# A change to a kernel

A Trainium2 kernel in raw Bass. Each change is traced through the code before it is run; then its result is given, and at the end why.

## The kernel

This version passes the check below. Parts that the changes do not touch are left out, as marked.

~~~python
from contextlib import ExitStack
import numpy as np
import concourse.bass as bass
from concourse import mybir
F32 = mybir.dt.float32
BF16 = mybir.dt.bfloat16
I32 = mybir.dt.int32
U32 = mybir.dt.uint32
ALU = mybir.AluOpType
ACT = mybir.ActivationFunctionType
AXX = mybir.AxisListType.X
P = 128
# ... lines 13 to 15 left out
PAD_DST = 4095.0
class Steps:
    def __init__(self, eng, sem, per, t):
        self.eng, self.sem, self.per, self.t, self.k = eng, sem, per, t, 0
# ... lines 20 to 25 left out
def build_gnn(nc, x, src, dst, edge_type, edge_weight, w_self, w_neigh, gcn_w1, gcn_b1, gcn_w2,
              gcn_b2, hop_w, hop_b, rel_w0, rel_b0, rel_w1, rel_b1, out):
    N, D = x.shape
    E = src.shape[0]
    HID = gcn_w1.shape[1]
    REL = rel_w0.shape[0]
    TILES = -(-N // P)
    LAST = N - (TILES - 1) * P
    NPAD = TILES * P
    CHUNKS = -(-E // P)
    QUAD = 4
    QUADS = CHUNKS // QUAD
    VISITS = QUADS + TILES - 1
    KB = D // P
    BUCKETS = TILES + 1
    QP, QB = 104, 4
    F = QB * P
    GRING = 32
# ... lines 44 to 47 left out
    BOUNDS = P - 1
    TSHIFT = 7
    assert QP * QB == CHUNKS and CHUNKS % GRING == 0 and GRING == 2 * STAGE
    assert D == 256 and HID == P and E < CHUNKS * P and 1 << TSHIFT == P
    LOADED = [(lo, min(lo + 8, TILES - 1)) for lo in range(0, TILES - 1, 8)] + [(TILES - 1, TILES)]
    NORMED = LOADED[:-2] + [(LOADED[-2][0], TILES)]
    TAIL = E - (CHUNKS - 1) * P
    BCK = TILES + 1
    SLOTS = P * TILES * BCK
    HALF = 13
# ... lines 58 to 63 stand in the diff
    def groups_until(h):
        return (h // 2) * PER_TILE + (h % 2) * len(GROUPS[0])
# ... lines 66 to 71 left out
    with ExitStack() as ctx:
        def sb(name, shape, dt=F32):
            return ctx.enter_context(nc.sbuf_tensor(name, shape, dt))
        def psum(name, shape):
            return ctx.enter_context(nc.psum_tensor(name, shape, F32))
        def sem(name):
            return ctx.enter_context(nc.semaphore(name))
# ... lines 79 to 81 left out
        sorted_dram = dram("edges_sorted", (CHUNKS * P, 4))
# ... lines 83 to 87 left out
        t_sb = sb("t_sb", [P, TILES * D])
        gathered = sb("gathered", [P, GRING * D])
        stream = sb("stream", [P, 2, TILES * P])
        onehot = sb("onehot", [P, 2 * QUAD, P])
        iota = sb("iota", [P, P])
        tilebase = sb("tilebase", [P, BUCKETS])
        edges = sb("edges", [P, CHUNKS, 4])
        recs = sb("recs", [P, RECS, BCK, 4])
        local = sb("local", [P, 2, 2, BCK])
        pos_u = sb("pos_u", [P, CHUNKS], U32)
# ... lines 98 to 104 stand in the diff
        hdinv = sb("hdinv", [P, TILES])
        ident = sb("ident", [P, P])
        lower = sb("lower", [P, P])
        ones = sb("ones", [P, P])
        eps = sb("eps", [P, 1])
        wself_t = sb("wself_t", [P, KB, D])
        wneigh_t = sb("wneigh_t", [P, KB, D])
        hopw_t = sb("hopw_t", [P, KB, D])
# ... lines 113 to 130 left out
        drops = sb("drops", [P, 8])
        flag = sb("flag", [P, 1], I32)
# ... lines 133 to 163 stand in the diff
        c_block = t_sb[:, LANE:2 * LANE]
# ... lines 165 to 174 left out
        tot, base, totals = (scratch(32)[:, 0:BUCKETS] for _ in range(3))
        ends = [scratch(32 + BUCKETS) for _ in range(2)]
        agg = [psum("agg0", [P, 512]), psum("agg1", [P, 512])]
        turn_ps = psum("turn_ps", [P, 2 * KB, P])
# ... lines 179 to 187 stand in the diff
        s_x = sem("x_loaded")
        s_edge = sem("edges_loaded")
        s_w = sem("weights_loaded")
        s_wrel = [sem("rel_w0_loaded"), sem("rel_w1_loaded")]
        s_fill = sem("memory_filled")
# ... lines 193 to 211 stand in the diff
        s_scat = [sem(f"quad_of_rows_moved{k}") for k in range(GQ)]
# ... lines 213 to 219 left out
        s_wt = sem("weight_turned")
        s_wtc = sem("weight_turned_copied")
# ... lines 222 to 227 left out
        s_drops = sem("drops_counted")
        s_dropmm = sem("drops_summed")
        s_flag = sem("flag_ready")
        s_sorted = sem("records_sorted")
        s_scat_stage = sem("scatter_stage_filled")
        s_bounds = sem("bounds_ready")
        s_srt = sem("sorted_reloaded")
# ... lines 235 to 244 left out
        c_stored = [sem(f"count_half_stored{j}") for j in range(2)]
# ... lines 246 to 279 left out
        sage = product + norm + second + ("square_ready", "length_ready", "degree_ready", "degree_root",
                                          "product2_ready", "product2_free")
# ... lines 282 to 359 left out
        def relation_rows(n, t):
            last = TILES - (4 if n == "hop2" else 2)
# ... lines 362 to 374 left out
        def _(sp):
            def load_x(done):
                for k, (lo, hi) in enumerate(LOADED[:-1]):
                    sp.dma_start(x_sb[:, lo * D:hi * D].rearrange("p (t d) -> p t d", d=D),
# ... lines 379 to 390 stand in the diff
            sp.dma_start(w1_sb[:], gcn_w1.rearrange("(k p) o -> p k o", p=P)).then_inc(s_w, 16)
# ... lines 392 to 396 left out
            sp.wait_ge(s_bounds, 1)
            for i in range(TILES + 1):
                if i < TILES:
                    last = sp.value_load(bounds[BOUNDS:P, i + 1:i + 2], min_val=0, max_val=QUADS - 1)
                    sp.wait_ge(scat_landed, last + 1)
# ... lines 402 to 406 left out
                if i >= 1:
                    t = i - 1
                    for part in range(2):
                        for at in range(groups_until(2 * t + part + 1))[-2:]:
                            who, done = evicted_by(at)
                            sp.wait_ge(evicted[who], done)
                        sp.dma_start(dense(w_dram, t, part), half(t, part)).then_inc(w_stored[t % 2][part], 16)
                        lo, hi = PARTS[part]
                        sp.dma_start(dense(c_dram, t, part), c_block[:, lo * P:hi * P]).then_inc(c_stored[part], 16)
# ... lines 416 to 421 left out
            sp.wait_ge(s_flag, 1)
            with sp.If(irregular(sp) > 0):
                for part in range(2):
                    sp.wait_ge(c_stored[part], 16 * TILES)
                    for k in range(2):
                        sp.wait_ge(w_stored[k][part], 16 * ((TILES + 1 - k) // 2))
                sp.wait_ge(g_clear, 1)
# ... lines 429 to 438 stand in the diff
                        if t >= 1:
# ... lines 440 to 442 left out
            for k, n in enumerate(DENSE):
                of = c_dram if n in ("gcn1", "gcn2") else w_dram
                for t in range(TILES):
                    at = TILES * (k + 1) + t
                    for part in range(2):
                        if n == "gcn1":
                            sp.wait_ge(c_stored[part], 16 * (t + 1))
# ... lines 450 to 452 left out
                        sp.dma_start(half(at, part), dense(of, t, part)).then_inc(s_stream[at % 2][part], 16)
                if n == "gcn1":
                    load_relations(rel_w0, rel_b0, s_wrel[0])
            for pi, n in enumerate(RELS):
# ... lines 457 to 460 left out
                for q in range(QUADS):
                    sp.wait_ge(s_scat[q % GQ], (q // GQ + (pi + 1) * ROUNDS + 1) * (16 * QUAD))
                    sp.sem_inc(quad_landed, 1)
# ... lines 464 to 499 stand in the diff
                    pool.indirect_dma_start(
                        recs_dram, bass.IndirectOffsetOnAxis(ap=pos_u[0:rows, c:c + 1], axis=0),
                        edges[0:rows, c, :], None).then_inc(s_scat[q % GQ], 16)
                if q >= 2:
                    pool.wait_ge(s_scat[(q - 2) % GQ], ((q - 2) // GQ + 1) * 16 * QUAD)
                    pool.sem_inc(scat_landed, 1)
            for q in range(QUADS - 2, QUADS):
                pool.wait_ge(s_scat[q % GQ], (q // GQ + 1) * 16 * QUAD)
                pool.sem_inc(scat_landed, 1)
            pool.wait_ge(s_flag, 1)
            with pool.If(irregular(pool) > 0):
                pool.wait_ge(s_sort_pos, 1)
                with pool.Fori(0, BLOCKS) as r:
                    nc.gpsimd.tensor_copy(stage_idx[:], sort_pos[:, bass.ds(r * STAGE, STAGE)]
                                          ).then_inc(s_scat_stage, 1)
                    nc.gpsimd.tensor_copy(stage_rec[:].rearrange("p (c f) -> p c f", f=4),
                                          edges[:, bass.ds(r * STAGE, STAGE), :]).then_inc(s_scat_stage, 1)
# ... lines 517 to 527 left out
            for pi, n in enumerate(RELS):
                for g in range(REL // 2):
                    pool.wait_ge(pair_stored[g], 16 * TILES * (pi + 1) + 1)
                for c in range(CHUNKS):
                    slot = c % GRING
                    if c % QUAD == 0:
                        pool.wait_ge(quad_free, pi * (QUADS - 1) + c // QUAD + 1)
                    pool.indirect_dma_start(
                        gathered[:, slot * D:(slot + 1) * D], None, tables[n],
                        bass.IndirectOffsetOnAxis(ap=idx_rel[:, c:c + 1], axis=0)
                    ).then_inc(s_scat[slot // QUAD], 16)
        @block.tensor
# ... lines 540 to 546 stand in the diff
                        pe.wait_ge(s_edgef, first + b - 1)
                    for f in range(4):
# ... lines 549 to 571 stand in the diff
                    pe.wait_ge(s_wtc, k)
                for m in range(KB):
                    for j in range(KB):
                        mm = pe.transpose(turn_ps[:, j * KB + m, :],
# ... lines 576 to 584 stand in the diff
                    mm = pe.transpose(turn_ps[:, k, :], r, ident[:])
                mm.then_inc(S[n, "rows_turned"], 1)
            def turn_normed(n, t, b):
# ... lines 588 to 592 left out
                for k in range(KB):
                    mm = pe.transpose(normed_ps[n][:, k, :], normed[:, b, k * P:(k + 1) * P], ident[:])
                mm.then_inc(S[n, "normed_turned"], 1)
            def product(to, rows_t, blocks, done):
                for k, w in enumerate(blocks):
                    mm = pe.matmul(to, rows_t[:, k, :], w, start=(k == 0), stop=(k == len(blocks) - 1))
                mm.then_inc(done, 1)
# ... lines 600 to 619 left out
            pe.sem_inc(S["sage", "product2_free"], 1)
            pe.sem_inc(S["sage", "product_free"], 1)
            pe.sem_inc(S["sage", "rows_turned"], 1)
            pe.sem_inc(S["sage", "normed_turned"], 2)
# ... lines 624 to 660 left out
            for i in range(2 * (TILES - 1) + 9):
# ... lines 662 to 670 left out
                if i % 2:
# ... lines 672 to 675 left out
                    if 0 <= (i - 7) // 2 < TILES:
                        turn_normed("sage", (i - 7) // 2, ((i - 7) // 2) % 2)
                else:
                    if 0 <= (i - 8) // 2 < TILES:
# ... lines 680 to 685 stand in the diff
                pe.sem_inc(g_acc_free, 1)
# ... lines 687 to 695 stand in the diff
                        pe.wait_ge(g_ready, 1)
                        pe.sem_clear(g_ready)
                        pe.matmul(agg[0][:, 0:2 * P], src_hot[:, 0, 0, :],
                                  pair_hot[:, 0, 0, :, :].rearrange("p k d -> p (k d)"),
                                  start=first and k == 0, stop=True, skip_group_check=True)
                        pe.matmul(agg[1][:, 0:1], pair_hot[:, 0, 0, 1, :], ones[:, 0:1], start=first and k == 0,
                                  stop=True, skip_group_check=True).then_inc(g_free, 1)
# ... lines 703 to 766 left out
            def visits_of(n):
# ... lines 768 to 770 left out
                def group(q, t, b, half_, first=False):
                    u = q + t
                    pe.wait_ge(quad_landed, q + (quads0 + 1))
                    for k in range(QUAD):
# ... lines 775 to 781 left out
                        elif k == 0 and not first:
                            mm.then_inc(quad_free, 1)
# ... lines 784 to 792 left out
            for n in RELS:
# ... lines 794 to 796 left out
                    pe.sem_inc(S[n, "rows_turned"], 1)
# ... lines 798 to 829 stand in the diff
                act.wait_ge(s_rstd, 2 * (k + 1))
# ... lines 831 to 836 stand in the diff
                act.wait_ge(S[n, "rows_turned"], count(n, t) + 2)
                nc.scalar.copy(turned[:, 0:blocks, :].rearrange("p k o -> p (k o)"),
                               turn_ps[:, 0:blocks, :].rearrange("p k o -> p (k o)")
                               ).then_inc(S[n, "turned_copied"], 1)
            def copy_normed(n, t):
                act.wait_ge(S[n, "normed_turned"], count(n, t) + 3)
                nc.scalar.copy(normed_t[:], normed_ps[n][:, 0:KB, :]).then_inc(S[n, "normed_copied"], 1)
# ... lines 844 to 977 left out
        def _(dve):
            prep = Steps(dve, s_prep, 0, 0)
            def stats(k):
                lo, hi = NORMED[k]
                for t in range(lo, hi):
                    nc.vector.bn_stats(bn_all[:, t, :], xt(t)).then_inc(s_bn, 1)
                dve.wait_ge(s_bn, hi)
                for t in range(lo, hi):
                    nc.vector.bn_aggr(mv_all[:, t, :], bn_all[:, t, :]).then_inc(s_mv, 1)
            def scales(k):
                lo, hi = NORMED[k]
                dve.wait_ge(s_std, k + 1)
                nc.vector.reciprocal(rstd_all[:, lo:hi], rstd_all[:, lo:hi]).then_inc(s_rstd, 1)
# ... lines 991 to 1086 stand in the diff
                nc.vector.bn_aggr(small[:, 0, 0:2], bnst[:]).then_inc(S[n, "var_ready"], 1)
            def norm_rows(n, step, t, rows, to):
# ... lines 1089 to 1100 left out
            def relations(n, t):
                rows, shared = relation_rows(n, t)
                for g in range(REL // 2):
# ... lines 1104 to 1106 left out
                    nc.vector.tensor_tensor(rows[:, 2 * g:2 * g + 2, :], y_ps[g][:], relb_sb[:], ALU.add
                                            ).then_inc(S[n, "y_added"], 1)
            def sage_degrees(n, t):
# ... lines 1110 to 1115 stand in the diff
                dve.sem_inc(S[n, "degree_ready"], 1)
            def sage_update(n, t):
# ... lines 1118 to 1166 left out
            def evict(h, group):
# ... lines 1168 to 1170 left out
                if group < 2:
# ... lines 1172 to 1174 left out
                    if t >= 1:
                        dve.wait_ge(c_stored[part], 16 * t)
# ... lines 1177 to 1183 left out
            for i in range(2 * (TILES - 1) + 9):
# ... lines 1185 to 1187 left out
                if i % 2 == 0:
                    if 0 <= (i - 4) // 2 < TILES:
                        sage_degrees("sage", (i - 4) // 2)
                    if 0 <= (i - 6) // 2 < TILES:
# ... lines 1192 to 1197 stand in the diff
                    if ahead and group == 1:
                        onehots(i + 1, "dst")
# ... lines 1200 to 1211 left out
            def bucket_ends(sums_):
# ... lines 1213 to 1215 left out
                for j in range(5):
# ... lines 1217 to 1224 stand in the diff
                dve.wait_ge(s_totmm, 1)
                end = bucket_ends(prod[:, 0:BUCKETS])
                prep(nc.vector.tensor_copy(totals, prod[:, 0:BUCKETS]))
# ... lines 1228 to 1232 left out
                with dve.Fori(0, BUCKETS) as t:
# ... lines 1234 to 1239 left out
                    step(nc.vector.scalar_tensor_tensor(mask, scan[1][:, 256:], base[:, bass.ds(t, 1)], mask,
                                                        ALU.add, ALU.mult))
                    step(nc.vector.tensor_tensor(pos, pos, mask, ALU.add))
                    step.close()
# ... lines 1244 to 1250 stand in the diff
                            edge = edges[:, bass.ds(q * QUAD + k, 1), :].rearrange("p c f -> p (c f)")
# ... lines 1252 to 1255 left out
                            nc.vector.tensor_scalar(pair_hot[:, 0, 0, 1, :], iota[:], tilebase[:, bass.ds(t, 1)],
                                                    edge[:, 1:2], ALU.add, ALU.is_equal).then_inc(g_cnt, 1)
                            dve.wait_ge(g_cnt, 1)
                            dve.sem_clear(g_cnt)
                            nc.vector.tensor_scalar(pair_hot[:, 0, 0, 0, :], pair_hot[:, 0, 0, 1, :], edge[:, 2:3],
                                                    None, ALU.mult).then_inc(g_ready, 1)
# ... lines 1262 to 1403 left out
~~~

## The check

Each version is built for the chip and then run in the instruction-level simulator with its race detector on. The run must end, and the outputs must be finite and agree with the reference within bounds. A version can fail by a data race, a semaphore race, a deadlock, NaN or inf, wrong values, a read of memory that it has not written, or a refusal by the build. The simulator fills memory that was never written with NaN and refuses most reads of bytes that still belong to an earlier tile.

## Change 1, to the kernel above

~~~diff
--- before.py
+++ after.py
@@ -58,6 +58,9 @@
     PARTS = ((0, HALF), (HALF, TILES))
     HALVES = 2 * TILES
     RECS = 3
+    GR = 16
+    RANKED = CHUNKS // GR
+    COLS = GR * TILES
     BANKS = 3
     GROUPS = [[list(range(a, min(a + 2, hi))) for a in range(lo, hi, 2)] for lo, hi in PARTS]
     PER_TILE = sum(len(g) for g in GROUPS)
@@ -98,7 +101,9 @@
         idx_rel = sb("idx_rel", [P, CHUNKS], U32)
         stage_idx = sb("stage_idx", [P, STAGE], U32)
         stage_rec = sb("stage_rec", [P, STAGE * 4])
-        tails = sb("tails", [P, QB, TILES])
+        carry = sb("carry", [P, 2, TILES])
+        lower_b = sb("lower_b", [P, P], BF16)
+        ones_b = sb("ones_b", [P, P], BF16)
         bounds = sb("bounds", [P, TILES + 1], I32)
         degc = sb("degc", [P, TILES])
         dinv = sb("dinv", [P, TILES, 2])
@@ -133,31 +138,26 @@
         post2n = sb("post2n", [P, D])
         flat_i = gathered[0:QP, 0:3 * F].bitcast(I32)
         flat_w = gathered[0:QP, 3 * F:4 * F]
-        flat_next = gathered[0:QP, 4 * F:5 * F].bitcast(I32)
-        flat_f = gathered[0:QP, 5 * F:9 * F]
-        flat_s = gathered[0:QP, 9 * F:13 * F]
-        place = gathered[0:QP, 9 * F:10 * F]
-        stays = gathered[0:QP, 10 * F:11 * F]
-        rank, carried, beyond, over = (gathered[0:QP, 11 * F + k * P:11 * F + (k + 1) * P] for k in range(4))
-        spill, limit = (gathered[0:QP, 12 * F + k * P:12 * F + (k + 1) * P] for k in range(2))
-        drop = gathered[0:QP, 13 * F:14 * F]
-        tile_of = gathered[0:QP, 13 * F:14 * F].bitcast(I32)
-        src_tile = gathered[0:QP, 14 * F:15 * F]
-        dst_tile = gathered[0:QP, 15 * F:16 * F]
+        flat_f = gathered[0:QP, 4 * F:7 * F]
+        tile_of = gathered[0:QP, 7 * F:9 * F].bitcast(I32)
+        flat_tile = gathered[0:QP, 9 * F:11 * F]
+        row_next = gathered[0:QP, 11 * F:11 * F + 2].bitcast(I32)
+        ended = gathered[0:QP, 11 * F + 32:11 * F + 32 + TILES]
+        drop = gathered[0:QP, 12 * F:13 * F]
+        flat_s = gathered[0:QP, 4 * F:8 * F]
         LANE = TILES * P
-        hits = t_sb[0:QP, 0:LANE]
-        runs = t_sb[0:QP, LANE:2 * LANE]
-        reset = stream[0:QP, 0, :]
-        picked = stream[0:QP, 1, :]
+        hot_src = t_sb[:, 0:CHUNKS * TILES // 2].bitcast(BF16).rearrange("p (c s) -> p c s", s=TILES)
+        picked = stream[:, 0, 0:2 * COLS].rearrange("p (k n) -> p k n", k=2)
+        number = stream[:, 1, 0:2 * GR]
+        number_i = stream[:, 1, 32:32 + 2 * GR].bitcast(I32)
+        number_l = stream[:, 1, 64:64 + 2 * GR].bitcast(I32)
+        spill = stream[:, 1, 96:96 + 2 * GR]
+        lies = stream[:, 1, 128:128 + 2 * GR]
         relw_flat = relw[:].rearrange("p k r d -> p (k r d)")
         empty = relw_flat[:, 0:TILES * BCK * 4]
         G0 = TILES * BCK * 4
-        goes_on = [relw_flat[0:QP, G0 + a:G0 + a + (QB - b) * QP]
-                   for b, a in enumerate((0, 4 * QP, 7 * QP, 9 * QP))]
-        first_diag = [relw_flat[0:QP, G0 + (10 + b) * QP:G0 + (11 + b) * QP] for b in range(QB)]
+        src_tile, first_slot, spills = (relw_flat[:, G0 + k * CHUNKS:G0 + (k + 1) * CHUNKS] for k in range(3))
         wraw = y_sb[:].rearrange("p r d -> p (r d)")
-        near_within = t_sb[:, 0:TILES * QUADS // 2].bitcast(BF16).rearrange("p (t q) -> p t q", t=TILES)
-        groups = t_sb[:, 3 * F:3 * F + TILES]
         pair_hot = gathered[:, 0:2 * 14 * 2 * P].rearrange("p (s b k d) -> p s b k d", s=2, b=14, k=2)
         src_hot = relw_flat[:, 0:2 * 14 * P].rearrange("p (s b d) -> p s b d", s=2, b=14)
         hot_sum = relw_flat[:, 2 * 14 * P:2 * 14 * P + 4 * P].rearrange("p (k d) -> p k d", k=4)
@@ -179,9 +179,10 @@
         prod = psum("prod", [P, 512])
         y_ps = [psum(f"y{g}", [P, 2, D]) for g in range(REL // 2)]
         prod2 = y_ps[0][:, 1, 0:HID]
-        row_ps = prod[0:QP, 0:QB * QP]
-        pos_ps = y_ps[2][:].rearrange("p a b -> p (a b)")
-        carry_ps = y_ps[3][:].rearrange("p a b -> p (a b)")[0:QP, 0:QB * TILES]
+        tiles_ps = [agg[k][:, 0:QB * QP] for k in range(2)]
+        rank_ps = [y_ps[2 + k][:].rearrange("p a b -> p (a b)") for k in range(2)]
+        ends_ps = prod[:, 0:TILES]
+        drops_ps = y_ps[1][:, 0, 0:1]
         built_ps = y_ps[1:]
         normed_ps = {"sage": y_ps[0][:].rearrange("p a (b c) -> p (a b) c", c=P), "hop2": turn_ps}
         normed_ps["sage2"] = normed_ps["sage"]
@@ -193,19 +194,20 @@
         s_pad = sem("padding_ready")
         s_const = sem("constants_made")
         s_prep = sem("prep_dve_steps")
+        s_src = sem("sources_loaded")
+        s_dst = sem("destinations_loaded")
+        s_next = sem("next_rows_loaded")
+        s_tile = sem("flat_tiles_ready")
+        s_tile_t = sem("flat_tiles_turned")
         s_flat = sem("flat_fields_ready")
         s_flat_t = sem("flat_fields_turned")
         s_edgef = sem("edge_fields_copied")
-        s_stays = sem("run_marks_ready")
-        s_reset = sem("run_marks_spread")
-        s_reset_free = sem("run_marks_used")
-        s_diag = sem("first_tiles_on_diagonal")
-        s_rows = sem("first_tiles_in_rows")
-        s_goes = sem("runs_compared")
-        s_tails = sem("run_tails_counted")
-        s_carry = sem("run_carries_summed")
-        s_place = sem("places_ready")
-        s_place_t = sem("places_turned")
+        s_ended = sem("row_ends_compared")
+        s_endmm = sem("row_ends_counted")
+        s_hot = sem("source_tile_onehots_ready")
+        s_ranked = sem("groups_numbered")
+        s_carry = sem("counts_carried")
+        s_picked = sem("numbers_picked")
         s_pos = sem("positions_ready")
         s_prefill = sem("buckets_emptied")
         s_empty = sem("empty_records_made")
@@ -379,12 +381,23 @@
                                  x[lo * P:hi * P].rearrange("(t p) d -> p t d", p=P)).then_inc(done, 16)
             def load_last(done):
                 sp.dma_start(x_sb[0:LAST, (TILES - 1) * D:TILES * D], x[(TILES - 1) * P:N]).then_inc(done, 16)
-            load_x(s_x)
+            def load_edges(a, to, done):
+                sp.dma_start(to[0:QP - 1, :], a[0:(QP - 1) * F].rearrange("(q e) -> q e", e=F)).then_inc(done, 16)
+                sp.dma_start(to[QP - 1:QP, 0:E - (QP - 1) * F],
+                             a[(QP - 1) * F:E].rearrange("(q e) -> q e", q=1)).then_inc(done, 16)
             sp.wait_ge(s_pad, 1)
-            load_last(s_x)
+            load_edges(src, flat_i[:, 0:F], s_src)
+            load_edges(dst, flat_i[:, F:2 * F], s_dst)
+            load_edges(edge_type, flat_i[:, 2 * F:3 * F], s_edge)
+            load_edges(edge_weight, flat_w, s_edge)
+            sp.dma_start(row_next[0:QP - 2], dst[0:(QP - 1) * F].rearrange("(q e) -> q e", e=F)[1:QP - 1, 0:2]
+                         ).then_inc(s_next, 16)
+            sp.dma_start(row_next[QP - 2:QP - 1], dst[(QP - 1) * F:(QP - 1) * F + 2].rearrange("(q e) -> q e", q=1)
+                         ).then_inc(s_next, 16)
             sp.wait_ge(s_empty, 1)
             sp.dma_start(recs_dram.rearrange("(p c) f -> p (c f)", p=P), empty).then_inc(s_prefill, 16)
-            sp.wait_ge(s_edge, 16 * 15)
+            load_x(s_x)
+            load_last(s_x)
             for k, w in enumerate((w_self, w_neigh, hop_w)):
                 sp.dma_start(wraw[:, k * KB * D:(k + 1) * KB * D].rearrange("p (m i) -> p m i", m=KB),
                              w.rearrange("(m p) i -> p m i", p=P)).then_inc(s_w, 16)
@@ -429,10 +442,7 @@
                 load_x(g_x)
                 load_last(g_x)
                 sp.wait_ge(s_sorted, 16 * CHUNKS)
-                for b in range(QB):
-                    sp.dma_start(flat_s[:, b * 4 * P:(b + 1) * 4 * P],
-                                 sorted_dram[b * QP * P:(b + 1) * QP * P].rearrange("(q e) f -> q (e f)", q=QP)
-                                 ).then_inc(s_srt, 16)
+                sp.dma_start(flat_s, sorted_dram.rearrange("(q e) f -> q (e f)", q=QP)).then_inc(s_srt, 16)
                 sp.wait_ge(g_stored, 16 * 2 * TILES * TILES)
                 for t in range(TILES):
                     for part in range(2):
@@ -464,36 +474,39 @@
             sp.wait_ge(s_out, 16 * TILES)
         @block.gpsimd
         def _(pool):
-            nc.gpsimd.memset(flat_i[:, 0:QB * P], 0).then_inc(s_fill, 1)
-            nc.gpsimd.memset(flat_i[:, QB * P:2 * QB * P], int(PAD_DST)).then_inc(s_fill, 1)
-            nc.gpsimd.memset(flat_i[:, 2 * QB * P:3 * QB * P], 0).then_inc(s_fill, 1)
-            nc.gpsimd.memset(flat_w, 0.0).then_inc(s_fill, 1)
-            nc.gpsimd.memset(flat_next, int(PAD_DST)).then_inc(s_fill, 1)
+            for k, value in enumerate((0, int(PAD_DST), 0)):
+                nc.gpsimd.memset(flat_i[:, (k + 1) * F - P:(k + 1) * F], value).then_inc(s_fill, 1)
+            nc.gpsimd.memset(flat_w[:, F - P:F], 0.0).then_inc(s_fill, 1)
+            nc.gpsimd.memset(row_next, int(PAD_DST)).then_inc(s_fill, 1)
             nc.gpsimd.memset(x_sb[:, (TILES - 1) * D:TILES * D], 0.0).then_inc(s_fill, 1)
             pool.wait_ge(s_fill, 6)
             pool.sem_inc(s_pad, 1)
+            nc.gpsimd.memset(empty, -1.0).then_inc(s_empty, 1)
             nc.gpsimd.iota(iota[:], pattern=[[1, P]], base=0, channel_multiplier=0,
                            allow_small_or_imprecise_dtypes=True).then_inc(s_const, 1)
             nc.gpsimd.iota(tilebase[:], pattern=[[P, BUCKETS]], base=0, channel_multiplier=0,
                            allow_small_or_imprecise_dtypes=True).then_inc(s_const, 1)
             nc.gpsimd.memset(ident[:], 0.0).then_inc(s_fill, 1)
             nc.gpsimd.memset(lower[:], 0.0).then_inc(s_fill, 1)
-            pool.wait_ge(s_fill, 8)
+            nc.gpsimd.memset(lower_b[:], 0.0).then_inc(s_fill, 1)
+            pool.wait_ge(s_fill, 9)
             nc.gpsimd.affine_select(out=ident[:], in_=ident[:], compare_op=ALU.not_equal, fill=1.0,
                                     base=0, pattern=[[-1, P]], channel_multiplier=1).then_inc(s_const, 1)
-            nc.gpsimd.affine_select(out=lower[:], in_=lower[:], compare_op=ALU.is_ge, fill=1.0,
-                                    base=0, pattern=[[-1, P]], channel_multiplier=1).then_inc(s_const, 1)
+            for to in (lower, lower_b):
+                nc.gpsimd.affine_select(out=to[:], in_=to[:], compare_op=ALU.is_ge, fill=1.0,
+                                        base=0, pattern=[[-1, P]], channel_multiplier=1).then_inc(s_const, 1)
             nc.gpsimd.memset(ones[:], 1.0).then_inc(s_const, 1)
             nc.gpsimd.memset(eps[:], LN_EPS).then_inc(s_const, 1)
-            nc.gpsimd.memset(empty, -1.0).then_inc(s_empty, 1)
+            nc.gpsimd.memset(ones_b[:], 1.0).then_inc(s_const, 1)
             nc.gpsimd.memset(h_sb[:, :, D:D + 1], 1.0).then_inc(s_const, 1)
             pool.wait_ge(s_prefill, 16)
             for q in range(QUADS):
                 for k in range(QUAD):
                     c = q * QUAD + k
-                    if c % QP == 0:
-                        pool.wait_ge(s_edgef, c // QP + 1)
-                        pool.wait_ge(s_pos, c // QP + 1)
+                    if c == 0:
+                        pool.wait_ge(s_edgef, QB)
+                    if c % (2 * GR) == 0:
+                        pool.wait_ge(s_pos, c // (2 * GR) + 1)
                     if k == 0 and q >= GQ:
                         pool.wait_ge(s_scat[q % GQ], (q // GQ) * 16 * QUAD)
                     rows = P if c < CHUNKS - 1 else TAIL
@@ -540,7 +553,13 @@
         def _(pe):
             pe.sem_inc(pair_free, 4)
             pe.sem_inc(sum_free, 2)
-            pe.wait_ge(s_const, 7)
+            pe.wait_ge(s_const, 9)
+            for k in range(2):
+                pe.wait_ge(s_tile, k + 1)
+                for b in range(QB):
+                    mm = pe.transpose(tiles_ps[k][:, b * QP:(b + 1) * QP],
+                                      flat_tile[:, k * F + b * P:k * F + (b + 1) * P], ident[0:QP, 0:QP])
+                mm.then_inc(s_tile_t, 1)
             def turn_edges(rows, first):
                 for b in range(QB):
                     if first + b >= 2:
@@ -549,23 +568,29 @@
                         mm = pe.transpose(y_ps[b % 2][0:P, f // 2, (f % 2) * P:(f % 2) * P + QP],
                                           rows(b, f), ident[0:QP, 0:QP])
                     mm.then_inc(s_flat_t, 1)
+            def count_ends(done):
+                pe.wait_ge(s_ended, done)
+                pe.matmul(ends_ps, ones[0:QP, :], ended, start=True, stop=True).then_inc(s_endmm, 1)
             pe.wait_ge(s_flat, 1)
-            turn_edges(lambda b, f: flat_f[:, (f * QB + b) * P:(f * QB + b + 1) * P], 0)
-            pe.wait_ge(s_diag, QB)
-            for b in range(QB):
-                mm = pe.matmul(row_ps[:, b * QP:(b + 1) * QP], ones[0:QP, 0:QP], first_diag[b], start=True, stop=True)
-            mm.then_inc(s_rows, 1)
-            for b in range(QB):
-                pe.wait_ge(s_goes, QB)
-                pe.wait_ge(s_tails, b + 1)
-                for a in range(b + 1):
-                    mm = pe.matmul(carry_ps[:, b * TILES:(b + 1) * TILES],
-                                   goes_on[a][:, (b - a) * QP:(b - a + 1) * QP], tails[0:QP, a, :],
-                                   start=a == 0, stop=a == b)
-                mm.then_inc(s_carry, 1)
-                pe.wait_ge(s_place, b + 1)
-                pe.transpose(pos_ps[:, b * QP:(b + 1) * QP], place[:, b * P:(b + 1) * P], ident[0:QP, 0:QP]
-                             ).then_inc(s_place_t, 1)
+            pe.wait_ge(s_edge, 16 * 4)
+            turn_edges(lambda b, f: (flat_w if f == 2 else flat_f[:, (0, F, 0, 2 * F)[f]:(0, F, 0, 2 * F)[f] + F]
+                                     )[:, b * P:(b + 1) * P], 0)
+            count_ends(1)
+            for g in range(RANKED):
+                pe.wait_ge(s_hot, g // 2 + 1)
+                if g >= 2:
+                    pe.wait_ge(s_picked, g - 1)
+                hot = hot_src[:, g * GR:(g + 1) * GR, :].rearrange("p c s -> p (c s)")
+                pe.matmul(rank_ps[g % 2][:, 0:COLS], lower_b[:], hot, start=True, stop=True, skip_group_check=True)
+                for j in range(1, GR + 1):
+                    mm = pe.matmul(rank_ps[g % 2][:, j * TILES:COLS + TILES], ones_b[:],
+                                   hot[:, 0:COLS + TILES - j * TILES], start=False, stop=True, skip_group_check=True)
+                if g >= 1:
+                    pe.wait_ge(s_carry, g)
+                    mm = pe.matmul(rank_ps[g % 2][:, 0:COLS + TILES].rearrange("p (c s) -> p c s", s=TILES), ident[:],
+                                   carry[:, (g - 1) % 2, :].unsqueeze(1).broadcast_to([P, GR + 1, TILES]),
+                                   start=False, stop=True, skip_group_check=True)
+                mm.then_inc(s_ranked, 1)
             pe.wait_ge(s_w, 16 * 8)
             for k in range(3):
                 if k >= 1:
@@ -576,9 +601,6 @@
                                           wraw[:, (k * KB + m) * D + j * P:(k * KB + m) * D + (j + 1) * P], ident[:])
                 mm.then_inc(s_wt, 1)
             pe.wait_ge(s_wtc, 3)
-            pe.wait_ge(s_drops, 1)
-            pe.matmul(agg[0][:, 0:1], ones[0:QP, :], drops[0:QP, 7:8], start=True, stop=True).then_inc(s_dropmm, 1)
-            pe.wait_ge(s_flag, 1)
             def turn(n, rows, t):
                 pe.wait_ge(S[n, "rows_ready"], count(n, t) + 1)
                 for k, r in enumerate(rows):
@@ -680,6 +702,9 @@
                         sage_table("sage", (i - 8) // 2)
                     if 0 <= (i - 4) // 2 < TILES:
                         rows_product("sage", (i - 4) // 2, columns(wneigh_t, wself_t))
+            pe.wait_ge(s_drops, 1)
+            pe.matmul(drops_ps, ones[:], drops[:, 1:2], start=True, stop=True).then_inc(s_dropmm, 1)
+            pe.wait_ge(s_flag, 1)
             with pe.If(irregular(pe) > 0):
                 pe.sem_inc(g_sum_free, 2)
                 pe.sem_inc(g_free, 1)
@@ -687,9 +712,9 @@
                 pe.wait_ge(s_tot, 1)
                 pe.matmul(prod[:, 0:BUCKETS], ones[:], tot, start=True, stop=True)
                 pe.matmul(prod[:, 64:64 + BUCKETS], lower[:], tot, start=True, stop=True).then_inc(s_totmm, 1)
-                pe.wait_ge(s_srt, 16 * QB)
-                turn_edges(lambda b, f: flat_s[:, b * 4 * P:(b + 1) * 4 * P].rearrange("q (e f) -> q f e", f=4)[:, f, :],
-                           QB)
+                pe.wait_ge(s_srt, 16)
+                turn_edges(lambda b, f: flat_s.rearrange("q (e f) -> q f e", f=4)[:, f, b * P:(b + 1) * P], QB)
+                count_ends(2)
                 pe.wait_ge(s_bounds, 2)
                 def general_group(q, half_, first=False):
                     for k in range(QUAD):
@@ -798,32 +823,8 @@
                 over_tiles(pe, visits_of(n), parts[n])
         @block.scalar
         def _(act):
-            act.wait_ge(s_pad, 1)
-            full = (CHUNKS - QP) * P
-            for a, to, off in ((dst, flat_i[:, F:2 * F], 0), (dst, flat_next, 1), (src, flat_i[:, 0:F], 0),
-                               (edge_type, flat_i[:, 2 * F:3 * F], 0), (edge_weight, flat_w, 0)):
-                act.dma_start(to[:, 0:F - P].rearrange("q (b e) -> q b e", e=P),
-                              a[off:off + full].rearrange("(b q e) -> q b e", q=QP, e=P)).then_inc(s_edge, 16)
-                act.dma_start(to[0:QP - 1, F - P:F],
-                              a[off + full:off + full + (QP - 1) * P].rearrange("(q e) -> q e", e=P)
-                              ).then_inc(s_edge, 16)
-                act.dma_start(to[QP - 1:QP, F - P:F - P + TAIL - off],
-                              a[off + full + (QP - 1) * P:E].rearrange("(q e) -> q e", q=1)).then_inc(s_edge, 16)
-            act.wait_ge(s_const, 7)
+            act.wait_ge(s_const, 9)
             nc.scalar.activation(small[:, 0, 20:21], eps[:], ACT.Sqrt).then_inc(s_warm, 1)
-            def spread(b):
-                act.wait_ge(s_stays, 1)
-                if b:
-                    act.wait_ge(s_reset_free, b)
-                nc.scalar.copy(reset.rearrange("q (s e) -> q s e", e=P),
-                               stays[:, b * P:(b + 1) * P].unsqueeze(1).broadcast_to([QP, TILES, P])
-                               ).then_inc(s_reset, 1)
-            for b in range(QB):
-                spread(b)
-            for k, w in enumerate((wself_t, wneigh_t, hopw_t)):
-                act.wait_ge(s_wt, k + 1)
-                nc.scalar.copy(w[:].rearrange("p k o -> p (k o)"),
-                               turn_ps[:].rearrange("p k o -> p (k o)")).then_inc(s_wtc, 1)
             for k, (lo, hi) in enumerate(NORMED):
                 act.wait_ge(s_mv, hi)
                 nc.scalar.activation(rstd_all[:, lo:hi], mv_all[:, lo:hi, 1], ACT.Sqrt, bias=eps[:]).then_inc(s_std, 1)
@@ -831,6 +832,10 @@
                 for t in range(lo, hi):
                     nc.scalar.activation(ht(t), xt(t), ACT.Relu, scale=rstd_all[:, t:t + 1],
                                          bias=shift_all[:, t:t + 1]).then_inc(s_scaled, 1)
+            for k, w in enumerate((wself_t, wneigh_t, hopw_t)):
+                act.wait_ge(s_wt, k + 1)
+                nc.scalar.copy(w[:].rearrange("p k o -> p (k o)"),
+                               turn_ps[:].rearrange("p k o -> p (k o)")).then_inc(s_wtc, 1)
             for g in range(REL // 2):
                 act.sem_inc(pair_stored[g], 1)
             def copy_turned(n, blocks, t):
@@ -991,96 +996,88 @@
                 dve.wait_ge(s_rstd, 2 * k + 1)
                 nc.vector.scalar_tensor_tensor(shift_all[:, lo:hi], mv_all[:, lo:hi, 0], -1.0, rstd_all[:, lo:hi],
                                                ALU.mult, ALU.mult).then_inc(s_rstd, 1)
-            dve.wait_ge(s_edge, 16 * 15)
-            for f, k in ((0, 0), (1, 1), (3, 2)):
-                prep(nc.vector.tensor_copy(flat_f[:, f * F:(f + 1) * F], flat_i[:, k * F:(k + 1) * F]))
-            nc.vector.tensor_copy(flat_f[:, 2 * F:3 * F], flat_w).then_inc(s_flat, 1)
-            dve.wait_ge(s_const, 7)
+            def tiles_of(k, done):
+                tiles = tile_of[:, k * F:(k + 1) * F]
+                dve.wait_ge(done, 16 * 2)
+                prep(nc.vector.tensor_scalar(tiles, flat_i[:, k * F:(k + 1) * F], TSHIFT, None, ALU.logical_shift_right))
+                nc.vector.tensor_copy(flat_tile[:, k * F:(k + 1) * F], tiles).then_inc(s_tile, 1)
+            def onehots_of_tiles(k):
+                chunks = slice(2 * k * GR, 2 * (k + 1) * GR)
+                nc.vector.tensor_tensor(hot_src[:, chunks, :],
+                                        src_tile[:, chunks].unsqueeze(2).broadcast_to([P, 2 * GR, TILES]),
+                                        iota[:, 0:TILES].unsqueeze(1).broadcast_to([P, 2 * GR, TILES]), ALU.is_equal
+                                        ).then_inc(s_hot, 1)
+            def by_chunk(of):
+                return of.rearrange("p (b q) -> p b q", b=QB)
+            tiles_of(0, s_src)
+            tiles_of(1, s_dst)
+            dve.wait_ge(s_const, 9)
+            dve.wait_ge(s_tile_t, 1)
+            prep(nc.vector.tensor_copy(src_tile.rearrange("p (q b) -> p b q", b=QB), by_chunk(tiles_ps[0])))
+            onehots_of_tiles(0)
+            dve.wait_ge(s_edge, 16 * 4)
+            prep(nc.vector.tensor_copy(flat_f[:, 0:2 * F], flat_i[:, 0:2 * F]))
+            nc.vector.tensor_copy(flat_f[:, 2 * F:3 * F], flat_i[:, 2 * F:3 * F]).then_inc(s_flat, 1)
+            turned_dst = by_chunk(tiles_ps[1])
+            dve.wait_ge(s_tile_t, 2)
+            src_b, first_b, spills_b = (of.rearrange("p (q b) -> p b q", b=QB) for of in (src_tile, first_slot, spills))
+            prep(nc.vector.scalar_tensor_tensor(first_b, turned_dst, float(BCK), src_b, ALU.mult, ALU.add))
+            prep(nc.vector.tensor_tensor(spills_b, turned_dst, src_b, ALU.is_equal))
+            prep(nc.vector.scalar_tensor_tensor(spills, src_tile, -float(TILES), spills, ALU.add, ALU.mult))
+            prep(nc.vector.tensor_scalar(spills, spills, float(P * TILES * BCK), None, ALU.add))
             def copy_edges(first):
                 for b in range(QB):
                     dve.wait_ge(s_flat_t, first + b + 1)
                     nc.vector.tensor_copy(
-                        edges[:, b * QP:(b + 1) * QP, :],
+                        edges[:].rearrange("p (q b) f -> p b q f", b=QB)[:, b, :, :],
                         y_ps[b % 2][:].rearrange("p a (g e) -> p e (a g)", g=2)[:, 0:QP, :]
                     ).then_inc(s_edgef, 1)
                 dve.wait_ge(s_edgef, first + QB)
-            prep(nc.vector.tensor_tensor(drop, flat_i[:, F:2 * F], flat_next, ALU.is_gt))
-            prep(nc.vector.tensor_reduce(drops[0:QP, 0:1], drop, AXX, ALU.add))
-            for to, k in ((dst_tile, 1), (src_tile, 0)):
-                prep(nc.vector.tensor_scalar(tile_of, flat_i[:, k * F:(k + 1) * F], TSHIFT, None, ALU.logical_shift_right))
-                prep(nc.vector.tensor_copy(to, tile_of))
-            by_chunk = dst_tile.rearrange("q (b e) -> q b e", e=P)
-            stays_b = stays.rearrange("q (b e) -> q b e", e=P)
-            prep(nc.vector.memset(stays_b[:, :, 0:1], 0.0))
-            prep(nc.vector.tensor_tensor(stays_b[:, :, 1:P], by_chunk[:, :, 1:P], by_chunk[:, :, 0:P - 1], ALU.is_equal))
-            dve.sem_inc(s_stays, 1)
-            for b in range(QB):
-                nc.vector.tensor_scalar(first_diag[b], ident[0:QP, 0:QP], dst_tile[:, b * P:b * P + 1], None, ALU.mult
-                                        ).then_inc(s_diag, 1)
+            def count_ends(last, done):
+                nc.vector.scalar_tensor_tensor(ended, tilebase[0:QP, 0:TILES], float(P - 1),
+                                               last.broadcast_to([QP, TILES]), ALU.add, ALU.is_ge).then_inc(s_ended, 1)
+                dve.wait_ge(s_endmm, done)
+                prep(nc.vector.memset(bounds[:, 0:1], 0))
+                prep(nc.vector.tensor_copy(bounds[:, 1:], ends_ps))
+                dve.sem_inc(s_bounds, 1)
             copy_edges(0)
-            dve.wait_ge(s_rows, 1)
-            for b in range(QB):
-                prep(nc.vector.tensor_scalar(goes_on[b], row_ps[:, b * QP:QB * QP],
-                                             dst_tile[:, b * P + P - 1:b * P + P], None, ALU.is_equal))
-                nc.vector.tensor_tensor(goes_on[b][:, 0:QP], goes_on[b][:, 0:QP], lower[0:QP, 0:QP], ALU.mult
-                                        ).then_inc(s_goes, 1)
-            def bounds_and_indices():
+            count_ends(flat_f[:, 2 * F - 1:2 * F], 1)
+            for k in range(RANKED // 2):
+                if k + 1 < RANKED // 2:
+                    onehots_of_tiles(k + 1)
+                chunks = slice(2 * k * GR, 2 * (k + 1) * GR)
+                for j in range(2):
+                    g = 2 * k + j
+                    dve.wait_ge(s_ranked, g + 1)
+                    nc.vector.tensor_copy(carry[:, g % 2, :], rank_ps[j][:, COLS:COLS + TILES]).then_inc(s_carry, 1)
+                    nc.vector.tensor_tensor(picked[:, j, :], rank_ps[j][:, 0:COLS],
+                                            hot_src[:, g * GR:(g + 1) * GR, :].rearrange("p c s -> p (c s)"), ALU.mult
+                                            ).then_inc(s_picked, 1)
+                dve.wait_ge(s_picked, 2 * k + 2)
+                prep(nc.vector.tensor_reduce(number, picked.rearrange("p k (c s) -> p (k c) s", s=TILES), AXX, ALU.add))
+                prep(nc.vector.tensor_copy(number_i, number))
+                prep(nc.vector.tensor_scalar(number_l, number_i, 2 * P - 1, None, ALU.bitwise_and))
+                prep(nc.vector.tensor_copy(number, number_l))
+                prep(nc.vector.scalar_tensor_tensor(spill, number, float(P), spills[:, chunks], ALU.is_ge, ALU.mult))
+                prep(nc.vector.scalar_tensor_tensor(lies, number, float(TILES * BCK), first_slot[:, chunks],
+                                                    ALU.mult, ALU.add))
+                prep(nc.vector.tensor_tensor(lies, lies, spill, ALU.subtract))
+                nc.vector.tensor_copy(pos_u[:, chunks], lies).then_inc(s_pos, 1)
+                if k == 4:
+                    dve.wait_ge(s_x, 16 * len(LOADED))
+                if 4 <= k < 4 + len(NORMED):
+                    stats(k - 4)
+                    scales(k - 4)
+            dve.wait_ge(s_pos, RANKED // 2)
+            def index_relations():
                 nc.vector.scalar_tensor_tensor(idx_rel[:], edges[:, :, 3], float(NPAD), edges[:, :, 0],
                                                ALU.mult, ALU.add).then_inc(s_idx, 1)
-                near = slice(BOUNDS - 31, P)
-                group_ends = edges[:].rearrange("p (q k) f -> p q k f", k=QUAD)[near, :, QUAD - 1, 1]
-                prep(nc.vector.scalar_tensor_tensor(near_within[near],
-                                                    tilebase[near, 0:TILES].unsqueeze(2).broadcast_to([32, TILES, QUADS]),
-                                                    float(P - 1),
-                                                    group_ends.unsqueeze(1).broadcast_to([32, TILES, QUADS]),
-                                                    ALU.add, ALU.is_ge))
-                prep(nc.vector.tensor_reduce(groups[near], near_within[near], AXX, ALU.add))
-                prep(nc.vector.memset(bounds[near], 0))
-                prep(nc.vector.tensor_copy(bounds[near, 1:], groups[near]))
-                dve.sem_inc(s_bounds, 1)
-            bounds_and_indices()
-            hits3 = hits.rearrange("q (s e) -> q s e", e=P)
-            runs3 = runs.rearrange("q (s e) -> q s e", e=P)
-            picked3 = picked.rearrange("q (s e) -> q s e", e=P)
-            for b in range(QB):
-                st, dt = src_tile[:, b * P:(b + 1) * P], dst_tile[:, b * P:(b + 1) * P]
-                prep(nc.vector.tensor_tensor(hits3, st.unsqueeze(1).broadcast_to([QP, TILES, P]),
-                                             iota[0:QP, 0:TILES].unsqueeze(2).broadcast_to([QP, TILES, P]), ALU.is_equal))
-                dve.wait_ge(s_reset, b + 1)
-                prep(nc.vector.tensor_tensor_scan(runs, reset, hits, 0.0, ALU.mult, ALU.add))
-                dve.sem_inc(s_reset_free, 1)
-                nc.vector.tensor_copy(tails[0:QP, b, :], runs3[:, :, P - 1]).then_inc(s_tails, 1)
-                prep(nc.vector.tensor_tensor(picked, hits, runs, ALU.mult))
-                prep(nc.vector.tensor_reduce(rank, picked3.rearrange("q s e -> q e s"), AXX, ALU.add))
-                dve.wait_ge(s_carry, b + 1)
-                prep(nc.vector.tensor_tensor(picked3, hits3,
-                                             carry_ps[:, b * TILES:(b + 1) * TILES].unsqueeze(2).broadcast_to([QP, TILES, P]),
-                                             ALU.mult))
-                prep(nc.vector.tensor_reduce(carried, picked3.rearrange("q s e -> q e s"), AXX, ALU.add))
-                prep(nc.vector.scalar_tensor_tensor(carried, dt, dt[:, 0:1], carried, ALU.is_equal, ALU.mult))
-                prep(nc.vector.scalar_tensor_tensor(rank, rank, -1.0, carried, ALU.add, ALU.add))
-                prep(nc.vector.tensor_tensor(limit, st, dt, ALU.is_equal))
-                prep(nc.vector.tensor_scalar(limit, limit, float(P), float(P), ALU.mult, ALU.add))
-                prep(nc.vector.tensor_tensor(over, rank, limit, ALU.is_ge))
-                prep(nc.vector.tensor_reduce(drops[0:QP, b + 1:b + 2], over, AXX, ALU.add))
-                prep(nc.vector.tensor_scalar(beyond, rank, float(P), None, ALU.is_ge))
-                prep(nc.vector.tensor_scalar(spill, st, -1.0, float(TILES), ALU.mult, ALU.add))
-                prep(nc.vector.tensor_tensor(spill, spill, beyond, ALU.mult))
-                prep(nc.vector.tensor_tensor(spill, spill, st, ALU.add))
-                prep(nc.vector.scalar_tensor_tensor(spill, dt, float(BCK), spill, ALU.mult, ALU.add))
-                prep(nc.vector.scalar_tensor_tensor(rank, beyond, -float(P), rank, ALU.mult, ALU.add))
-                prep(nc.vector.scalar_tensor_tensor(spill, rank, float(TILES * BCK), spill, ALU.mult, ALU.add))
-                nc.vector.tensor_scalar(place[:, b * P:(b + 1) * P], spill, float(SLOTS - 1), None, ALU.min
-                                        ).then_inc(s_place, 1)
-                dve.wait_ge(s_place_t, b + 1)
-                nc.vector.tensor_copy(pos_u[:, b * QP:(b + 1) * QP], pos_ps[:, b * QP:(b + 1) * QP]).then_inc(s_pos, 1)
-            nc.vector.tensor_reduce(drops[0:QP, 7:8], drops[0:QP, 0:QB + 1], AXX, ALU.add).then_inc(s_drops, 1)
-            dve.wait_ge(s_dropmm, 1)
-            nc.vector.tensor_copy(flag[:], agg[0][:, 0:1]).then_inc(s_flag, 1)
-            dve.wait_ge(s_x, 16 * len(LOADED))
-            for k in range(len(NORMED)):
-                stats(k)
-                scales(k)
+            index_relations()
+            prep(nc.vector.memset(drops[:], 0.0))
+            prep(nc.vector.tensor_tensor(drop[:, 0:F - 1], flat_f[:, F:2 * F - 1], flat_f[:, F + 1:2 * F], ALU.is_gt))
+            dve.wait_ge(s_next, 16 * 2)
+            prep(nc.vector.tensor_tensor(drop[:, F - 1:F], flat_i[:, 2 * F - 1:2 * F], row_next[:, 0:1], ALU.is_gt))
+            prep(nc.vector.tensor_reduce(drops[0:QP, 0:1], drop, AXX, ALU.add))
             dve.wait_ge(s_wtc, 3)
             def norm_stats(n, step, rows):
                 step(nc.vector.bn_stats(bnst[:], rows))
@@ -1110,6 +1107,8 @@
                 b = t % 2
                 dve.wait_ge(S[n, "rows_ready"], count(n, t) + 1)
                 counted = post[:, D + 1:D + 2] if n == "sage" else degc[:, t:t + 1]
+                if n == "sage":
+                    prep(nc.vector.tensor_copy(degc[:, t:t + 1], counted))
                 prep(nc.vector.tensor_scalar(small[:, b, 6:7], counted, 1.0, None, ALU.add))
                 prep(nc.vector.tensor_scalar(small[:, b, 7:8], post[:, D:D + 1], 1.0, None, ALU.add))
                 prep(nc.vector.tensor_scalar(small[:, b, 8:10], small[:, b, 6:8], DEG_EPS, None, ALU.max))
@@ -1192,6 +1191,9 @@
                         sage_update("sage", (i - 6) // 2)
                 elif 0 <= (i - 7) // 2 < TILES:
                     sage_normed("sage", (i - 7) // 2)
+                if i == 2 * TILES + 3:
+                    prep(nc.vector.tensor_reduce(drops[:, 2:3], degc[:], AXX, ALU.add))
+                    nc.vector.tensor_tensor(drops[:, 1:2], drops[:, 0:1], drops[:, 2:3], ALU.subtract).then_inc(s_drops, 1)
                 for group in range(len(GROUPS[i % 2])) if i < HALVES else ():
                     if evicted_by(groups_until(i) + group)[0] == 1:
                         evict(i, group)
@@ -1217,8 +1219,13 @@
                     a, b = ends[j % 2], ends[(j + 1) % 2]
                     prep(nc.vector.tensor_tensor(b[:, 32:], a[:, 32:], a[:, 32 - (1 << j):-(1 << j)], ALU.add))
                 return ends[1][:, 32:]
+            dve.wait_ge(s_dropmm, 1)
+            nc.vector.tensor_scalar(flag[:], drops_ps, float(E), None, ALU.add).then_inc(s_flag, 1)
+            dve.wait_ge(s_flag, 1)
             with dve.If(irregular(dve) > 0):
                 dve.wait_ge(S["sage", "table_ready"], TILES)
+                for part in range(2):
+                    dve.wait_ge(c_stored[part], 16 * TILES)
                 nc.vector.memset(xt(TILES - 1), 0.0).then_inc(g_clear, 1)
                 bucket_totals()
                 dve.sem_inc(s_tot, 1)
@@ -1244,7 +1251,8 @@
                 prep(nc.vector.tensor_copy(sort_pos, pos))
                 dve.sem_inc(s_sort_pos, 1)
                 copy_edges(QB)
-                bounds_and_indices()
+                count_ends(flat_s[:, 4 * F - 3:4 * F - 2], 2)
+                index_relations()
                 def general_onehots(t, s):
                     def group(q, half_, first=False):
                         for k in range(QUAD):
~~~

### Trace

1. The diff, in order.
 - Constants: `GR=16`, `RANKED=26`, `COLS=16*TILES`.
 - SBUF: `tails` goes; `carry`, `lower_b`, `ones_b` come.
 - Views: new ones over `gathered`, `t_sb`, `stream`, `relw_flat`.
 - PSUM: `tiles_ps` on `agg`, `rank_ps` on `y_ps[2]` and `y_ps[3]`, `ends_ps` on `prod`, `drops_ps` on `y_ps[1]`.
 - Semaphores: about ten swapped.
 - SP: edge loads move here, x loads move later, and the sorted reload becomes one DMA.
 - Pool: memsets, constants and scatter waits.
 - PE: tile transposes, end counts, the 26-group numbering, later drops matmul.
 - ACT: edge DMAs and `spread` go; weight copies follow the norms.
 - DVE: the ranking is rewritten, norms are interleaved, and the flag is computed after the sage loop.

2. Edge loads. CHUNKS=416 gives E in 53121..53247. Row 103 starts at 52736, so it receives 385..511 elements. The memsets cover the last 128 columns, 384..511, of every row. All bytes are therefore written. The pool waits `s_fill` 6 (three plus weight, `row_next`, x) before `s_pad`, and SP waits `s_pad`. `s_src` and `s_dst` reach 32 each, `s_edge` 64, `s_next` 32, matching the waits on full totals. `row_next` rows 0..101 take dst rows 1..102, row 102 takes dst row 103, and row 103 keeps 4095.

3. Constants. `s_fill` reaches 9 with `ident`, `lower`, `lower_b`. `s_const`: iota, tilebase, three selects, ones, eps, ones_b, h_sb make 9. PE, ACT and DVE wait 9.

4. Views in `gathered` (8192 columns): flat_i 0:1536, flat_w to 2048, flat_f to 3584, tile_of to 4608, flat_tile to 5632, row_next 5632:5634, ended from 5664, drop 6144:6656. They are disjoint. `flat_s` 2048:4096 is used only in the irregular branch, clear of `ended`. `hot_src` needs 208*TILES columns of 256*TILES. `picked` needs 32*TILES of 128*TILES, and the `number` family ends at 160. SBUF growth is a few hundred bytes.

5. Chunk order. Row q holds edges 512q..512q+511, and block b is chunk 4q+b. The DVE writes `"p (q b) -> p b q"` for tiles and edges alike. Linear chunk order is preserved, so pool's `edges[0:rows, c, :]` matches `pos_u[..., c]`.

6. Does the accumulation open columns without a start? `start=True` covers 0:COLS; j=1 writes TILES:COLS+TILES with `start=False`. The Trainium skill's PSUM page says first_mm clears bits over the whole 2 KiB bank, so COLS..COLS+TILES is overwritten at j=1, then added to. j=16 adds hot chunk 0 there, leaving the group's total. `lower_b[p,j]` is 1 for j>p, a strict prefix. 17*TILES must fit 512: the printed 14-slot hot views with HALF=13 suit TILES near 25, giving 425. The exact TILES is not printed.

7. Handshake, first trips. g=0 waits `s_hot` 1, set before the DVE loop. The DVE waits `s_ranked` 1, copies carry (`s_carry` 1), picks (`s_picked` 1). g=1 waits `s_carry` 1. g=2 waits `s_hot` 2, which k=0 issues first through `onehots_of_tiles(1)`, and `s_picked` 1. Last: g=25 waits `s_hot` 13, `s_picked` 24, `s_carry` 25; all are reachable. Does the start at g overwrite columns still read by the carry copy of g-2? PE already waited `s_carry` g-1 at g-1, so no. `carry[g%2]` was last read by group g-1, which `s_ranked` g+1 covers. The DVE's unguarded reading of `hot_src` follows `s_ranked`, itself after PE's wait on `s_hot`.

8. Arithmetic. `number` is the running source-tile count modulo 256. Off the diagonal, 128 and above subtracts 128*TILES*BCK, so the slot is number mod 128. On the diagonal it lands in column TILES: d*BCK+TILES. A sorted bucket has consecutive numbers, so 128 (or 256) edges never collide. Excess ones overwrite and are caught by `E` minus counted degrees. Padding comes last and is excluded by TAIL. fp32 holds these integers exactly; the int conversion precedes the bitwise op.

9. Scatter waits: c%32==0 needs `s_pos` c//32+1, up to 13; the DVE makes 13. `edges` needs `s_edgef` 4, given by `copy_edges(0)`. `lies` is rewritten in k+1 only after `wait_ge(s_picked, 2k+2)`, whose instruction follows the pos_u copy on the DVE's strict FIFO.

10. Norms: at k=4 the DVE waits `s_x`; SP's x loads depend only on `s_empty` and `s_pad`. ACT waits `s_mv`, answers `s_std`, then waits `s_wt`; PE reaches that after 26 groups without needing ACT. There is no cycle.

11. Bounds. One row is one quad of 512 edges, so counting rows whose last dst lies at or below tile end equals the old group ends. Row 103 ends in 4095 and is never counted, keeping bounds at most 103. K=104, M=128 fills partition 127. `prod` is reused later, after PE waits `s_carry`, behind the bounds copy. The sorted branch reads column 4F-3, which is 511*4+1.

12. Flag. `sage_degrees(TILES-1)` runs at i=2T+2, and the drops reduction at i=2T+3. drops columns 0 (zeroed, then rows 0..103) and 2 are written. PE's matmul follows the loop; the DVE waits `s_dropmm` after its loop. `y_ps[1]` evictions by the DVE are over by then. Pool and SP wait `s_flag` with no sage duty printed after it; ACT's place is left out.

13. Does overlaying `src_hot` on `first_slot` race? Early tiles can load after `s_pos` 1, while the DVE is still at k=12 reading columns 3400..3432. Formerly ACT's `s_mv` wait came after all ranking; now it does not, and ACT's `s_wt` wait orders all but k=12's reads. If another engine than the DVE writes `src_hot`, and waits only for records, this is open. The writer stands in left-out lines; the printed DVE call is `onehots(i + 1, "dst")`. `pair_hot` and the PE banks are covered, since PE needs the DVE's dst one-hots, issued after ranking.

14. Weighing: counts, geometry and arithmetic close. The riskiest printed access is the reuse of `rank_ps` at g, closed by `s_carry` and `s_picked`. The residual risk is a race on `relw_flat` from step 13, not shown by printed lines. The forecast is a pass.

Verdict before the run: it passes the check (chance of passing: 66 in 100).

### Result

The version passed the check. It also gave the right result on a Trainium2 chip.

## Why change 1 passed

A near version deadlocked:

~~~text
DeadlockException: Deadlock detected!
simulate(): machine quiescent with 33 timeline(s) still parked — deadlock:
  core 0 I-107: parked on SemWait { wait: SyncWait { sync_type: semaphore, id: 167, ant_name: Some("blocks_evicted_by_dve"), wait_mode: sem_ge_imm, wait_value: Some(3), wait_reg: None }, receive_overhead_ns: 0 }
  core 0 I-15868: parked on SemWait { wait: SyncWait { sync_type: semaphore, id: 141, ant_name: Some("weight_turned"), wait_mode: sem_ge_imm, wait_value: Some(1), wait_reg: None }, receive_overhead_ns: 8 }
[cut]
~~~

From that version to this one:

~~~diff
--- before.py
+++ after.py
@@ -826,8 +826,4 @@
             act.wait_ge(s_const, 9)
             nc.scalar.activation(small[:, 0, 20:21], eps[:], ACT.Sqrt).then_inc(s_warm, 1)
-            for k, w in enumerate((wself_t, wneigh_t, hopw_t)):
-                act.wait_ge(s_wt, k + 1)
-                nc.scalar.copy(w[:].rearrange("p k o -> p (k o)"),
-                               turn_ps[:].rearrange("p k o -> p (k o)")).then_inc(s_wtc, 1)
             for k, (lo, hi) in enumerate(NORMED):
                 act.wait_ge(s_mv, hi)
@@ -837,4 +833,8 @@
                     nc.scalar.activation(ht(t), xt(t), ACT.Relu, scale=rstd_all[:, t:t + 1],
                                          bias=shift_all[:, t:t + 1]).then_inc(s_scaled, 1)
+            for k, w in enumerate((wself_t, wneigh_t, hopw_t)):
+                act.wait_ge(s_wt, k + 1)
+                nc.scalar.copy(w[:].rearrange("p k o -> p (k o)"),
+                               turn_ps[:].rearrange("p k o -> p (k o)")).then_inc(s_wtc, 1)
             for g in range(REL // 2):
                 act.sem_inc(pair_stored[g], 1)
~~~

The easiest break is a cycle through ACT. The DVE runs `stats(k - 4)` and `scales(k - 4)` inside its numbering loop. At `k == 4`, `dve.wait_ge(s_std, k + 1)` inside `scales` (there with k = 0) needs ACT's Sqrt. Until it passes, the DVE has issued carries for groups 0 to 9 only. PE can finish group 10, and group 11 parks on `pe.wait_ge(s_carry, g)`. The weight transposes that raise `s_wt` stand after all 26 groups.

In this version ACT runs the `NORMED` loop first, so `s_std` is raised from `s_mv` and the DVE goes on. Only afterwards does ACT execute `act.wait_ge(s_wt, k + 1)`.

The near version put the copies first. Its message shows I-15868 parked on "weight_turned" with value 1, which is ACT's first such wait. The loop is therefore ACT on PE, PE on DVE, DVE on ACT. The other two parked waits are not in the printed part of the message and are traced from the code. The "blocks_evicted_by_dve" wait is likely downstream.

The deciding rule comes from the code: a wait on a queue holds everything behind it.

The trace in hindsight. The forecast was right. Step 10 decided it, by giving ACT's order as `s_mv`, `s_std`, then `s_wt`. Its "without needing ACT" is false: group 11 needs `s_carry` 11, which the DVE issues only after `scales(0)` has met ACT's `s_std`. Step 9's rewrite in k+1 "only after `wait_ge(s_picked, 2k+2)`" is false: in iteration k+1 that wait is for 2k+4; 2k+2 belongs to iteration k. Step 14 named `rank_ps` reuse as riskiest and missed this order. Step 12's "evictions by the DVE are over by then" and step 13's one-hot writer rest on left-out lines. The pass, race detector on, shows no race reported for step 13's doubt in the simulated run.

To carry over. When work that waits on another engine is moved inside a loop that feeds a third, follow each engine's waits in queue order at that trip. Check that the answering engine has no earlier wait on something raised only after the loop.
